# A change to a kernel

A Trainium2 kernel in raw Bass. Each change is traced through the code before it is run; then its result is given, and at the end why.

## The inputs

From the reference program:

~~~python
kernel_name = 'mk_adaln_d1_jaxref_r8_c6b569'
~~~

The reference program's inputs, by name, type and shape:

~~~text
L0_attn_x: float32 [16, 256, 256]
L0_attn_Wq: float32 [256, 256]
L0_attn_bq: float32 [256]
L0_attn_Wk: float32 [256, 256]
L0_attn_bk: float32 [256]
L0_attn_Wv: float32 [256, 256]
L0_attn_bv: float32 [256]
L0_attn_Wo: float32 [256, 256]
L0_attn_bo: float32 [256]
L0_attn_spiral_weight: float32 [16]
L0_attn_helix_rotation: float32 [256]
L0_ffn_gate_w: float32 [256, 32]
L0_ffn_wg: float32 [32, 256, 96]
L0_ffn_wu: float32 [32, 256, 96]
L0_ffn_wd: float32 [32, 96, 256]
L0_ffn_sg: float32 [256, 192]
L0_ffn_su: float32 [256, 192]
L0_ffn_sd: float32 [192, 256]
L0_c: float32 [16, 256]
L0_wmod: float32 [256, 1536]
~~~

## The kernel

This version passes the check below. Parts that the changes do not touch are left out, as marked.

~~~python
from contextlib import ExitStack
import numpy as np
import concourse.bass as bass
from concourse import mybir
F32 = mybir.dt.float32
F32R = mybir.dt.float32r
I32 = mybir.dt.int32
U32 = mybir.dt.uint32
ACT = mybir.ActivationFunctionType
ALU = mybir.AluOpType
AX = mybir.AxisListType
B, S, D = 16, 256, 256
H, DH = 16, 16
P = 128
KD = D // P
TT = S // P
HG = 4
NHG = H // HG
MG = 8
NMG = H // MG
LAG = 10
TOK = B * S
E, FE, FS, TOPK = 32, 96, 192, 6
GU = 2 * KD * FE
WCOL = GU + D
SB = 2 * P
ER = TOK + SB
EB = ER // SB
NBLK = (TOK * TOPK + E * (SB - 1)) // SB
# ... lines 30 to 35 stand in the diff
STACK_AT = (((0, 32), (16, 48)), ((0, 16), (32, 48)))
ROWS = P
BLK = 32
ROUTED = dict(sc1=1, sc=2, top=3, idx=4, idxf=5, ksum=6, keps=7, kinv=8, place=9, slotf=10)
LN_SHIFT1, LN_SCALE1, GATE1, LN_SHIFT2, LN_SCALE2, GATE2 = 0, 2, 4, 6, 8, 10
def ge(eng, sem, value):
    if value > 0:
        eng.wait_ge(sem, value)
# ... lines 44 to 48 left out
def first(batch):
    return batch.n == 0
def steps(body):
# ... lines 52 to 59 stand in the diff
            return ctx.enter_context(nc.sbuf_tensor(name, shape, dt))
        def sem(name):
            return ctx.enter_context(nc.semaphore(name))
        iota_i = sb("iota_i", [P, E], I32)
        iota = sb("iota", [P, E])
        cT_sb = sb("cT_sb", [P, KD, B])
        c_exp = sb("c_exp", [P, KD, B])
        mod = sb("mod", [P, B, 12])
# ... lines 68 to 89 left out
        h1 = sb("h1", [P, KD, S])
        h1_hi = sb("h1_hi", [P, KD, S], F32R)
        h1_lo = sb("h1_lo", [P, KD, S], F32R)
# ... lines 93 to 98 stand in the diff
        mx = sb("mx", [P, TT, H])
        nm = sb("nm", [P, NMG, TT, BLK])
        nmt = sb("nmt", [P, NMG, TT, BLK])
        nmx = sb("nmx", [P, NMG, TT, P], F32R)
        pt = sb("pt", [P, 8, TT, S])
        o_sb = sb("o_sb", [P, NHG, S])
        o_inv = sb("o_inv", [P, TT, 2, HG])
# ... lines 106 to 112 stand in the diff
        att = sb("att", [P, KD, S])
        x4 = sb("x4", [P, TT, D])
# ... lines 115 to 117 left out
        modc = sb("modc", [P, B, 6])
        modT = sb("modT", [B * 6, P])
# ... lines 120 to 126 left out
        top_i = sb("top_i", [P, TT, 8], U32)
        top_f = sb("top_f", [P, TT, 8])
        eq = sb("eq", [P, TT, E, TOPK])
        mask = sb("mask", [P, TT, E])
        ksum = sb("ksum", [P, TT])
        kinv = sb("kinv", [P, TT])
# ... lines 133 to 139 stand in the diff
        ps_m = [ctx.enter_context(nc.psum_tensor(f"ps_m{i}", [P, 2, 256], F32)) for i in range(3)]
        names = """c_loaded mod1_loaded mod2_loaded w_loaded b_loaded late_loaded ident_zero ident_done iota_done
            silu_c mod_ready mod_done mod_step rot_step trig_done wsplit bias_done sel_step
            sel_set nmx_set rest_zero consts_stored v_ones moments_set
# ... lines 144 to 147 left out
            att_ready att_evac attT_ready x1_ready  z2T_ready h2_ready
            logits g_exp_done routed eq_done mask_done
# ... lines 150 to 160 stand in the diff
        def _(sp):
            sp.dma_start(xs[:, 0], x[0].rearrange("(t p) d -> p t d", p=P)).then_inc(x_loaded[0], 16)
# ... lines 163 to 175 left out
            def step(n0, n1, n2, n3, n4, n5, n6, m):
                if m.n == 2:
                    sp.wait_ge(s["pad_set"], 2)
# ... lines 179 to 182 left out
                    sp.dma_start(modr_dram.rearrange("b (j c) -> (b j) c", c=P), modT[:]).then_inc(s["modr_stored"], 16)
                for half in range(KD):
# ... lines 185 to 197 left out
                    if half == 0 and n4:
                        sp.wait_ge(s["x1_ready"], n4.done())
                        sp.dma_start(tokens(x1_dram, n4), x1[:]).then_inc(s["x1_stored"], 16)
# ... lines 201 to 204 left out
                if n3:
# ... lines 206 to 209 left out
                    sp.dma_start(modbc[:], modr_dram[bass.ds(n3.n, 1), 0:2 * D].rearrange("a (j c) -> (a j) c", j=2)
                                 .partition_broadcast(P)).then_inc(s["bc_loaded"], 16)
                if n4:
                    sp.wait_ge(s["h2_ready"], n4.done())
                    sp.dma_start(h2_dram[:, :, bass.ds(n4.n * S, S)].rearrange("k p c -> p k c"), h2[:])\
                        .then_inc(s["h2_stored"], 16)
# ... lines 216 to 221 stand in the diff
        @block.gpsimd
        def _(pool):
            g = nc.gpsimd
            g.memset(ident[:], 0.0).then_inc(s["ident_zero"], 1)
            pool.wait_ge(s["ident_zero"], 1)
            g.affine_select(out=ident[:], in_=ident[:], compare_op=ALU.not_equal, fill=1.0, base=0,
                            pattern=[[-1, P]], channel_multiplier=1).then_inc(s["ident_done"], 1)
            g.iota(iota_i[:], pattern=[[1, E]], base=0, channel_multiplier=0).then_inc(s["iota_done"], 1)
# ... lines 230 to 234 left out
            for j, low in enumerate(lows):
                pool.wait_ge(s["sel_step"], j + 1)
                g.affine_select(out=sel_f[:], in_=sel_f[:], compare_op=ALU.not_equal, fill=1.0, base=-low,
                                pattern=[[-1, MG]], channel_multiplier=1).then_inc(s["sel_step"], 1)
            g.tensor_copy(iota[:], iota_i[:]).then_inc(s["iota_done"], 1)
            def constants():
                pool.wait_ge(s["sel_step"], len(lows) + 1)
                g.tensor_copy(sel[:], sel_f[:].unsqueeze(2).broadcast_to([P, MG, P])).then_inc(s["sel_set"], 1)
                g.memset(padt[:], 0.0).then_inc(s["pad_set"], 1)
                pool.wait_ge(s["pad_set"], 1)
                g.memset(padt[:, IDC:IDC + 1], 1.0).then_inc(s["pad_set"], 1)
                g.memset(all_m[:], 1.0).then_inc(s["masks_set"], 1)
                pool.wait_ge(s["masks_set"], 1)
                g.affine_select(out=before_m[:], in_=all_m[:], compare_op=ALU.is_gt, fill=0.0, base=0,
# ... lines 249 to 254 stand in the diff
                    ge(pool, s["rows_copied"], n.done(TT))
                    ge(pool, s["ids_put"], n.done())
                    ge(pool, s["wk_done"], n.done())
                for j, k in tiles:
                    g.indirect_dma_start(
                        out=xs_dram, out_offset=bass.IndirectOffsetOnAxis(ap=slot_u[:, n.p, j, k:k + 1], axis=0),
                        in_=rows[:, n.p, j, k], in_offset=None, bounds_check=E * ER - 1, oob_is_err=False)\
                        .then_inc(xs_stored[n.p], 16)
            def newton(m):
                ge(pool, s["seed"], m.done())
                for i in range(3):
                    ops = ((nt[:, 1], rs[:], rs[:], None), (nt[:, 1], nt[:, 1], nt[:, 0], None),
                           (nt[:, 2], nt[:, 1], None, 1.5), (rs[:], rs[:], nt[:, 2], None))
                    for j, (o, a, b, c) in enumerate(ops):
                        if i or j:
                            ge(pool, s["rstd"], m.n * 12 + 4 * i + j)
                        if c is None:
                            g.tensor_tensor(o, a, b, ALU.mult).then_inc(s["rstd"], 1)
                        else:
                            g.tensor_scalar(o, a, c, None, ALU.add).then_inc(s["rstd"], 1)
            def step(n0, n1, n2, n3, n4, n5, n6, m):
                places = [(j, k) for j in range(TT) for k in range(TOPK)]
                for i, name in enumerate(("q_evac", "k_evac")):
                    if n1:
                        pool.wait_ge(s[name], n1.done())
                        for k in range(KD):
# ... lines 281 to 293 stand in the diff
                    pool.wait_ge(s["nmean_set"], n0.done())
# ... lines 295 to 313 stand in the diff
            act.wait_ge(s["c_loaded"], 16)
            a.activation(c_exp[:], cT_sb[:], ACT.Exp, scale=-1.0).then_inc(s["silu_c"], 1)
            def affine(out, bank, scales, shifts):
                for k in range(KD):
                    ins = a.activation(out[k], bank[:, k], ACT.Identity, bias=shifts[:, k:k + 1],
                                       scale=scales[:, k:k + 1])
                return ins
            def step(n0, n1, n2, n3, n4, n5, n6, m):
# ... lines 322 to 326 left out
                for i in range(H):
                    if n5 and i in (6, 7):
# ... lines 329 to 332 left out
                        a.activation(rows[:, n5.p, j, :, 0:D], h2t[:, j].unsqueeze(1).broadcast_to([P, TOPK, D]), ACT.Copy)\
                            .then_inc(s["rows_copied"], 1)
# ... lines 335 to 358 left out
                    if n4 and i == 3:
# ... lines 360 to 362 left out
                        affine([att[:, k] for k in range(KD)], ps_m[2], mod[:, n4.n, GATE1:], gbo[:, n4.n]).then_inc(s["att_evac"], 1)
# ... lines 364 to 377 left out
                    if n4 and i == 14:
# ... lines 379 to 381 left out
                        a.activation(h2[:], ps_m[2][:], ACT.Copy).then_inc(s["h2_ready"], 1)
# ... lines 383 to 386 left out
                    if n4 and i == 0:
                        act.wait_ge(s["oF_ready"], n4.done())
                        ge(act, s["att_ready"], n4.n)
                        a.activation(o_hi[:], ps_m[2][:], ACT.Copy).then_inc(s["o_hi_ready"], 1)
# ... lines 391 to 394 left out
            def o_copy(n, half):
                act.wait_ge(s["pv_done"], n.done(NHG, 2 * half + 2))
# ... lines 397 to 402 stand in the diff
            v.memset(mv[:], 1.0).then_inc(s["moments_set"], 1)
            def silu():
                dve.wait_ge(s["silu_c"], 1)
                v.tensor_scalar(c_exp[:], c_exp[:], 1.0, None, ALU.add).then_inc(s["silu_c"], 1)
# ... lines 407 to 409 left out
                v.tensor_tensor(cT_sb[:], cT_sb[:], c_exp[:], ALU.mult).then_inc(s["silu_c"], 1)
            def rotation():
                dve.wait_ge(s["b_loaded"], 5 * 16)
                v.tensor_scalar(rot[:, 0], rot[:, 1], TWO_PI / 4, None, ALU.add).then_inc(s["rot_step"], 1)
                dve.wait_ge(s["rot_step"], 1)
                v.tensor_scalar(rot_t[:], rot[:], 1.0 / TWO_PI, ROUND, ALU.mult, ALU.add).then_inc(s["rot_step"], 1)
                dve.wait_ge(s["rot_step"], 2)
                v.tensor_scalar(rot_t[:], rot_t[:], ROUND, None, ALU.subtract).then_inc(s["rot_step"], 1)
# ... lines 418 to 422 left out
                v.scalar_tensor_tensor(out=rot[:], in0=rot_t[:], scalar=-(TWO_PI - high), in1=rot[:], op0=ALU.mult,
                                       op1=ALU.add).then_inc(s["rot_step"], 1)
                dve.wait_ge(s["rot_step"], 5)
                v.tensor_scalar(rot[:], rot[:], 3.1415925, -3.1415925, ALU.min, ALU.max).then_inc(s["rot_step"], 1)
            def weights():
                dve.wait_ge(s["w_loaded"], 64)
                v.tensor_copy(w_hi[:], w_raw[:]).then_inc(s["wsplit"], 1)
                dve.wait_ge(s["wsplit"], 1)
                v.tensor_tensor(w_lo[:], w_raw[:], w_hi[:].bitcast(F32), ALU.subtract).then_inc(s["wsplit"], 1)
            def trigonometry():
                dve.wait_ge(s["trig_done"], 1)
                v.scalar_tensor_tensor(out=trig[:, 0], in0=trig[:, 0], scalar=float(DH) ** -0.5, in1=spi[:],
                                       op0=ALU.mult, op1=ALU.mult).then_inc(s["trig_done"], 1)
                dve.wait_ge(s["trig_done"], 2)
                v.tensor_tensor(bias_s[:], bias_qk[:], trig[:], ALU.mult).then_inc(s["bias_done"], 1)
            pm = ps1[0][:].rearrange("p a c -> p (a c)")[:, 0:12 * B].rearrange("p (j b) -> p b j", b=B)
            def modulation1():
# ... lines 440 to 442 left out
                v.tensor_scalar(mod[:, :, LN_SCALE1:LN_SCALE1 + 2], mod[:, :, LN_SCALE1:LN_SCALE1 + 2], 1.0, None,
                                ALU.add).then_inc(s["mod_done"], 1)
            def modulation2():
# ... lines 446 to 448 left out
                v.tensor_scalar(mod[:, :, LN_SCALE2:LN_SCALE2 + 2], mod[:, :, LN_SCALE2:LN_SCALE2 + 2], 1.0, None,
                                ALU.add).then_inc(s["mod_step"], 1)
# ... lines 451 to 467 left out
            def moments(n0, n4, m, part):
                rows = ([(xs[:, n0.p], 0)] if n0 else []) + ([(x1, TT)] if n4 else [])
# ... lines 470 to 499 left out
                elif part == 4:
                    dve.wait_ge(s["half_v"], m.done(2, 2))
                    v.tensor_scalar(rs[:].bitcast(I32), nt[:, 2].bitcast(I32), -1.0, float(0x5F3759DF), ALU.mult,
                                    ALU.add).then_inc(s["seed"], 1)
# ... lines 504 to 513 left out
            def reduce(n2, h):
                dve.wait_ge(s["scores1"], n2.done(H, h + 1))
                v.tensor_reduce(mx[:, :, h], ps1[h % 2][:], axis=AX.X, op=ALU.max).then_inc(s["max_done"], 1)
            def negate_max(n, g, part):
                heads = mx[:, :, MG * g:MG * g + MG]
                hi, lo = nm[:, g, :, 0:MG], nm[:, g, :, MG:2 * MG]
                if part == 0:
                    ge(dve, s["nmx_set"], 2)
                    dve.wait_ge(s["max_done"], n.done(H, MG * g + MG))
                    v.tensor_scalar(hi.bitcast(F32R), heads, -1.0, None, ALU.mult).then_inc(s["nm_hi"], 1)
                elif part == 1:
                    dve.wait_ge(s["nm_hi"], n.done(NMG, g + 1))
                    v.scalar_tensor_tensor(out=lo.bitcast(F32R), in0=heads, scalar=-1.0, in1=hi, op0=ALU.mult,
                                           op1=ALU.subtract).then_inc(s["nm_lo"], 1)
# ... lines 528 to 535 left out
            def normalise(n, half, part):
                bank = ps_m[1 - half][:].rearrange("p t (a g c) -> p t a g c", a=2, g=HG)
                if part == 0:
                    dve.wait_ge(s["oT_ready"], n.done(2, half + 1))
                    v.reciprocal(o_inv[:], bank[:, :, :, :, DH]).then_inc(s["o_recip"], 1)
                else:
# ... lines 542 to 544 left out
                    for i in range(TT):
                        ins = v.tensor_tensor(out[:, i], bank[:, i, :, :, 0:DH].rearrange("p a g c -> p (a g) c"),
                                              o_inv[:, i].rearrange("p a g -> p (a g)").unsqueeze(2)
                                              .broadcast_to([P, 2 * HG, DH]), ALU.mult)
# ... lines 549 to 555 stand in the diff
                    v.tensor_scalar(sc1[:], g_exp[:], 1.0, None, ALU.add).then_inc(s["routed"], 1)
                if i == 1:
                    dve.wait_ge(s["routed"], n5.done(len(ROUTED), ROUTED["sc1"]))
# ... lines 559 to 585 left out
                if i == 7:
                    v.tensor_reduce(ksum[:], top[:, :, 0:TOPK], axis=AX.X, op=ALU.add).then_inc(s["routed"], 1)
                if i == 8:
                    dve.wait_ge(s["routed"], n5.done(len(ROUTED), ROUTED["ksum"]))
                    v.tensor_scalar(kinv[:], ksum[:], 1e-20, None, ALU.add).then_inc(s["routed"], 1)
# ... lines 591 to 600 left out
                if i == 11:
                    bank = ps_m[0][:].rearrange("p a c -> p (a c)")
# ... lines 603 to 607 left out
                if i == 12:
                    bank = ps_m[0][:].rearrange("p a c -> p (a c)")
                    dve.wait_ge(s["rb_done"], n5.done())
                    v.tensor_tensor(run[:], bank[:, TT * E:(TT + 1) * E], run[:], ALU.add).then_inc(s["rank_used"], 1)
# ... lines 612 to 622 left out
                if i == 17:
                    ge(dve, s["rows_copied"], n5.done(TT))
                    dve.wait_ge(s["routed"], n5.done(len(ROUTED), ROUTED["slotf"]))
                    v.tensor_copy(slot_u[:, n5.p], slot_f[:]).then_inc(s["slots_ready"], 1)
            def step(n0, n1, n2, n3, n4, n5, n6, m):
                for h in range(H):
# ... lines 629 to 641 left out
                    if n4 and h == 5:
# ... lines 643 to 646 left out
                        v.tensor_tensor(x1[:], ps_m[2][:], x4[:], ALU.add).then_inc(s["x1_ready"], 1)
# ... lines 648 to 653 left out
                    if first(m) and h == 7:
                        silu()
                        rotation()
                        modulation1()
# ... lines 658 to 667 stand in the diff
                        v.tensor_copy(run[:], base[:]).then_inc(s["base_set"], 1)
                    if n4 and h == 11:
                        ge(dve, s["z2T_ready"], n4.n)
                        ge(dve, s["rows_copied"], n4.n * TT)
# ... lines 672 to 695 left out
                    if n2 and h == 15:
                        negate_max(n2, 1, 0)
# ... lines 698 to 703 stand in the diff
            pm = ps1[0][:].rearrange("p a c -> p (a c)")
            def modulate(j0, j1):
                for j in range(j0, j1):
                    for k in range(KD):
                        ins = t.matmul(pm[:, j * B:(j + 1) * B], wmod_sb[:, k, j * P:(j + 1) * P], cT_sb[:, k],
# ... lines 709 to 720 left out
            def use(bank, evacuated, value):
                if last[bank]:
                    pe.wait_ge(*last[bank])
                last[bank] = s[evacuated], value
                return ps_m[bank]
# ... lines 726 to 763 left out
            def project(n1, i, name, bank):
# ... lines 765 to 767 left out
                bank = use(bank, f"{name}_evac", n1.done())
# ... lines 769 to 777 left out
            def transpose_heads(n, half):
                pe.wait_ge(s["o_evac"], n.done(2, half + 1))
                bank = use(1 - half, "o_norm", n.done(2, half + 1))
# ... lines 781 to 785 left out
            def step(n0, n1, n2, n3, n4, n5, n6, m):
                for i in range(H):
                    if n2:
                        scores1(n2, i)
                    if n4 and i == 2:
                        pe.wait_ge(s["o_lo_ready"], n4.done())
                        bank = use(2, "att_evac", n4.done())
# ... lines 793 to 807 left out
                    if m.n == 1 and i == 13:
                        pe.wait_ge(s["mod_done"], 2)
                        t.transpose(ps1[1][0:B * 6].rearrange("p a c -> p (a c)")[:, 0:P],
                                    modc[:].rearrange("p b j -> p (b j)"), ident[:]).then_inc(s["modT_ready"], 1)
                    if n1 and i == 10:
                        project(n1, 2, "v", 0)
                    if n0 and i == 12:
                        pe.wait_ge(s["z_ready"], n0.done())
                        transposes(use(1, "h1_ready", n0.done()), z).then_inc(s["zT_ready"], 1)
# ... lines 817 to 820 left out
                    if n4 and i == 0:
                        pe.wait_ge(s["o_norm"], n4.done(2))
                        transposes(use(2, "o_lo_ready", n4.done()), o_n).then_inc(s["oF_ready"], 1)
                    if n3 and i == 3:
                        pv(n3, 1)
                    if n4 and i == 4:
                        pe.wait_ge(s["att_evac"], n4.done())
                        transposes(use(2, "x1_ready", n4.done()), att).then_inc(s["attT_ready"], 1)
                    if n3 and i == 9:
                        transpose_heads(n3, 0)
                    if n5 and i == 6:
                        pe.wait_ge(s["mask_done"], n5.done())
                        ge(pe, s["masks_set"], 2)
                        bank = use(0, "rank_used", n5.done())[:].rearrange("p a c -> p (a c)")
# ... lines 835 to 840 left out
                    if n4 and i == 13:
                        pe.wait_ge(s["h2t_ready"], n4.done())
                        transposes(use(2, "h2_ready", n4.done()), h2t).then_inc(s["z2T_ready"], 1)
                    if n3 and i == 14:
                        transpose_heads(n3, 1)
                    if n4 and i == 15:
                        pe.wait_ge(s["h2_ready"], n4.done())
                        bank = use(2, "g_exp_done", n4.done())
                        ge(pe, s["late_loaded"], 32)
                        for j in range(TT):
                            for k in range(KD):
                                ins = t.matmul(bank[:, 0, j * E:(j + 1) * E], h2[:, k, j * P:(j + 1) * P], gw[:, k],
                                               start=k == 0, stop=k == KD - 1)
                        ins.then_inc(s["logits"], 1)
# ... lines 855 to 861 stand in the diff
            return ctx.enter_context(nc.sbuf_tensor(name, shape, dt))
        def sem(name):
# ... lines 864 to 870 stand in the diff
        wd_s = sb("wd_s", [P, 2, 2, D], F32R)
        xin = sb("xin", [P, XB, TT, RW])
        x_hi = sb("x_hi", [P, 2, KD, SB], F32R)
        x_lo = sb("x_lo", [P, 2, KD, SB], F32R)
        iw = sb("iw", [P, IB, TT, 2], U32)
        sg = sb("silu_g", [FE, 2, SB])
        a32 = sb("act32", [FE, 2, SB])
# ... lines 878 to 895 stand in the diff
            n = int(np.prod(shape[1:]))
            part = flat[0:shape[0], taken[0]:taken[0] + n].bitcast(dt)
# ... lines 898 to 903 left out
        yk = carve([P, 3, TT, TOPK * D])
# ... lines 905 to 908 left out
        gated = carve([P, 2, TT, D])
        o_sb = carve([P, 2, TT, D])
# ... lines 911 to 924 stand in the diff
        yk_loaded = [sem(f"yk_loaded{i}") for i in range(3)]
        out_stored = [sem(f"out_stored{i}") for i in range(2)]
        block = ctx.enter_context(nc.Block())
        def group_of(e):
            return [e0 <= e < e1 for e0, e1 in GROUPS].index(True)
        def expert(e):
            return wres[:, bass.ds(e, 1)].rearrange("p a (h c) -> p (a h) c", h=2)
        @block.sync
        def _(sp):
            def weights(g):
# ... lines 935 to 945 stand in the diff
                    sp.wait_ge(pads_stored[j % PB], 16 * (j // PB + 1))
                ge(sp, s["xT_ready"], j - XB + 1)
# ... lines 948 to 962 stand in the diff
            sp.wait_ge(s["gucp_done"], N)
            sp.wait_ge(s["wdcp_done"], N)
            sp.dma_start(ws[:], wall[E:E + 2].rearrange("j p c -> p j c"))\
                .then_inc(s["ws_loaded"], 16)
            def load_h(n):
                ge(sp, s["xlo_done"], N + n - 1)
                sp.dma_start(h_in[:, n % 2], h2_dram[:, :, n * S:(n + 1) * S].rearrange("k p c -> p k c"))\
# ... lines 970 to 972 left out
            for i in range(YB):
                sp.wait_ge(y_stored[i], 16 * TT * ((N - i + YB - 1) // YB))
            for n in range(B):
                ge(sp, s["out_ready"], n - 2)
                sp.dma_start(yk[:, n % 3], yk_dram[n * S * TOPK:(n + 1) * S * TOPK]
                             .rearrange("(i q k) c -> q i (k c)", q=P, k=TOPK)).then_inc(yk_loaded[n % 3], 16)
                sp.dma_start(x1[:, n % 3], x1_dram[n].rearrange("(i q) c -> q i c", q=P)).then_inc(yk_loaded[n % 3], 16)
                sp.dma_start(gb[:, n % 3], modr_dram[n, 2 * D:3 * D].partition_broadcast(P))\
                    .then_inc(yk_loaded[n % 3], 16)
                if n + 2 < B:
                    load_h(n + 2)
            for i in range(2):
                sp.wait_ge(out_stored[i], 16 * (B // 2))
# ... lines 986 to 995 stand in the diff
                for i in range(TT):
                    g.indirect_dma_start(out=yk_dram,
                                         out_offset=bass.IndirectOffsetOnAxis(
                                             ap=iw[:, c % IB, i, 0:1], axis=0),
                                         in_=y_sb[:, c % YB, i], in_offset=None, bounds_check=TOK * TOPK - 1,
                                         oob_is_err=False).then_inc(y_stored[c % YB], 16)
# ... lines 1002 to 1009 left out
            for n in range(B):
# ... lines 1011 to 1013 left out
                g.tensor_tensor(gated[:, n % 2], acc[:, n % 2], gb[:, n % 3].unsqueeze(1).broadcast_to([P, TT, D]),
                                ALU.mult).then_inc(s["t_gated"], 1)
                pool.wait_ge(s["t_gated"], n + 1)
                ge(pool, out_stored[n % 2], 16 * (n // 2))
                g.tensor_tensor(o_sb[:, n % 2], gated[:, n % 2], x1[:, n % 3], ALU.add).then_inc(s["out_ready"], 1)
        @block.scalar
        def _(act):
            a = nc.scalar
# ... lines 1022 to 1030 stand in the diff
                split_hi(e0, e1 - e0)
            for u in range(2):
                split_next(u)
            def x_high(j):
                act.wait_ge(s["xT_ready"], j + 1)
                ge(act, s["gu_ready"], j - 1)
                a.activation(x_hi[:, j % 2], ps_x[j % 2][:], ACT.Copy).then_inc(s["xhi_done"], 1)
# ... lines 1038 to 1047 left out
            for b in range(N + 2):
                if b < N:
                    act.wait_ge(s["gu_ready"], b + 1)
                    ge(act, s["act_done"], b - 1)
                    a.activation(sg[:, b % 2], ps_gu[b % 2][0:FE, 0], ACT.Silu).then_inc(s["silu_done"], 1)
                if b + 2 < N:
                    x_high(b + 2)
                if b < N:
                    act.wait_ge(s["act_done"], b + 1)
                    ge(act, s["down_done"], b - 1)
                    a.activation(a_hi[:, b % 2], a32[:, b % 2], ACT.Copy).then_inc(s["ahi_done"], 1)
# ... lines 1059 to 1064 left out
            a.activation(gu_s[:, :, 0], ws[:, :, 0:GU], ACT.Copy).then_inc(s["w_hi_done"], 1)
            a.activation(wd_s[0:FE, :, 0], ws[0:FE, :, GU:WCOL], ACT.Copy).then_inc(s["w_hi_done"], 1)
            def h_high(n):
                act.wait_ge(h_loaded[n % 2], 16 * (n // 2 + 1))
                ge(act, s["gu_ready"], N + 2 * (n - 1))
                a.activation(x_hi[:, n % 2], h_in[:, n % 2], ACT.Copy).then_inc(s["xhi_done"], 1)
# ... lines 1071 to 1075 left out
            for n in range(B):
                for r in range(2):
                    c = 2 * n + r
                    act.wait_ge(s["gu_ready"], N + c + 1)
                    ge(act, s["act_done"], N + c - 1)
                    a.activation(sg[:, r], ps_gu[r][0:FE, 0], ACT.Silu).then_inc(s["silu_done"], 1)
                for r in range(2):
                    act.wait_ge(s["act_done"], N + 2 * n + r + 1)
                    ge(act, s["down_done"], N + n)
                    a.activation(a_hi[:, r], a32[:, r], ACT.Copy).then_inc(s["ahi_done"], 1)
                if n + 2 < B:
                    h_high(n + 2)
                if n >= 2:
                    store(n - 2)
            store(B - 2)
            store(B - 1)
# ... lines 1092 to 1125 stand in the diff
                                wres[:, e0:e0 + n, 0:WCOL], ALU.subtract).then_inc(s["w_lo_done"], 1)
            def split_next(u):
                e0, e1 = SPLITS[u]
# ... lines 1129 to 1135 left out
            def gu_copy(j, e):
                ge(dve, s["gu_ready"], j - 1)
                v.tensor_copy(gu_s[:, j % 2], expert(e)[:, :, 0:GU]).then_inc(s["gucp_done"], 1)
            def x_low(j):
                dve.wait_ge(s["xhi_done"], j + 1)
                v.tensor_tensor(x_lo[:, j % 2], ps_x[j % 2][:], x_hi[:, j % 2].bitcast(F32), ALU.subtract)\
                    .then_inc(s["xlo_done"], 1)
# ... lines 1143 to 1149 stand in the diff
                gu_copy(j, e_of[j])
                x_low(j)
                take(j)
            for b in range(N):
                if b + 2 < N:
                    e_of.append(which(b + 2))
                    ge(dve, s["w_lo_done"], splits_of(min(b + 2, E - 1)))
                    gu_copy(b + 2, e_of[b + 2])
                dve.wait_ge(s["silu_done"], b + 1)
                v.tensor_tensor(a32[:, b % 2], ps_gu[b % 2][0:FE, 1], sg[:, b % 2], ALU.mult).then_inc(s["act_done"], 1)
# ... lines 1160 to 1162 left out
                dve.wait_ge(s["ahi_done"], b + 1)
                ge(dve, s["down_done"], b - 1)
                v.tensor_tensor(a_lo[:, b % 2], a32[:, b % 2], a_hi[:, b % 2].bitcast(F32), ALU.subtract)\
                    .then_inc(s["alo_done"], 1)
# ... lines 1167 to 1169 left out
            dve.wait_ge(s["w_hi_done"], len(SPLITS) + 2)
            v.tensor_tensor(gu_s[:, :, 1], ws[:, :, 0:GU], gu_s[:, :, 0].bitcast(F32), ALU.subtract)\
                .then_inc(s["w_lo_done"], 1)
            v.tensor_tensor(wd_s[0:FE, :, 1], ws[0:FE, :, GU:WCOL], wd_s[0:FE, :, 0].bitcast(F32), ALU.subtract)\
                .then_inc(s["w_lo_done"], 1)
            def h_low(n):
                dve.wait_ge(s["xhi_done"], N + n + 1)
                v.tensor_tensor(x_lo[:, n % 2], h_in[:, n % 2], x_hi[:, n % 2].bitcast(F32), ALU.subtract)\
                    .then_inc(s["xlo_done"], 1)
# ... lines 1179 to 1193 left out
            for n in range(B):
                for r in range(2):
                    dve.wait_ge(s["silu_done"], N + 2 * n + r + 1)
                    dve.wait_ge(s["alo_done"], N + 2 * n - 1 + r if n else N)
                    v.tensor_tensor(a32[:, r], ps_gu[r][0:FE, 1], sg[:, r], ALU.mult).then_inc(s["act_done"], 1)
                for r in range(2):
                    dve.wait_ge(s["ahi_done"], N + 2 * n + r + 1)
                    v.tensor_tensor(a_lo[:, r], a32[:, r], a_hi[:, r].bitcast(F32), ALU.subtract)\
                        .then_inc(s["alo_done"], 1)
# ... lines 1203 to 1206 left out
            combine(B - 1)
        @block.tensor
        def _(pe):
            t = nc.tensor
            def products(out, pairs, start=True, stop=True):
                terms = [(a, b) for (ah, al), (bh, bl) in pairs for a, b in ((ah, bh), (ah, bl), (al, bh))]
# ... lines 1213 to 1222 stand in the diff
                for k in range(KD):
                    for i in range(TT):
                        ins = t.transpose(ps_x[j % 2][:, k, i * P:(i + 1) * P], xin[:, j % XB, i, k * P:(k + 1) * P],
                                          ident[:])
                ins.then_inc(s["xT_ready"], 1)
            def gate_up(b):
                pe.wait_ge(s["xlo_done"], b + 1)
# ... lines 1230 to 1236 left out
                ins.then_inc(s["gu_ready"], 1)
            def down(c):
                pe.wait_ge(s["alo_done"], c + 1)
# ... lines 1240 to 1255 left out
            pe.wait_ge(s["w_lo_done"], len(SPLITS) + 2)
            pe.wait_ge(s["y_done"], N)
            def shared_up(n):
                pe.wait_ge(s["xlo_done"], N + n + 1)
                for r in range(2):
# ... lines 1261 to 1266 left out
                    ins.then_inc(s["gu_ready"], 1)
            def shared_down(n):
                pe.wait_ge(s["alo_done"], N + 2 * n + 2)
# ... lines 1270 to 1281 left out
def program(nc, x, cT, wmod, wqT, wkT, wvT, woT, bq, bk, bv, bo, spiral, helix, gate_w, wall, out):
    h2_dram = nc.dram_tensor("h2_scratch", [KD, P, TOK], F32, kind="Internal").ap()
    x1_dram = nc.dram_tensor("x1_scratch", [B, S, D], F32, kind="Internal").ap()
    modr_dram = nc.dram_tensor("modr_scratch", [B, 6 * P], F32, kind="Internal").ap()
    xs_dram = nc.dram_tensor("xs_scratch", [E * ER + SB, RW], F32, kind="Internal").ap()
    yk_dram = nc.dram_tensor("yk_scratch", [TOK * TOPK, D], F32, kind="Internal").ap()
    with ExitStack() as ctx:
        ident = ctx.enter_context(nc.sbuf_tensor("ident", [P, P], F32))
# ... lines 1290 to 1298 stand in the diff
    a = {k.removeprefix("L0_"): np.asarray(v) for k, v in inputs.items()}
    def halves(vector):
# ... lines 1301 to 1309 left out
    wall = np.concatenate([columns(a["ffn_wg"], a["ffn_sg"]), columns(a["ffn_wu"], a["ffn_su"]),
# ... lines 1311 to 1326 left out
~~~

## The check

Each version is built for the chip and then run in the instruction-level simulator with its race detector on. The run must end, and the outputs must be finite and agree with the reference within bounds. A version can fail by a data race, a semaphore race, a deadlock, NaN or inf, wrong values, a read of memory that it has not written, or a refusal by the build. The simulator fills memory that was never written with NaN and refuses most reads of bytes that still belong to an earlier tile. The race detector takes semaphore waits and drains, with what follows from them, as order. Queue order serves between TensorE's matmuls and transposes, except in the row-tile case below; on another engine it does not order a compute instruction's write after an earlier compute instruction's read, whatever the distance. It also counts as data races, when nothing orders them, two engines on one PSUM bank and 32-partition quadrant, reads included; two matmuls from different row tiles of one tiling mode into one bank and quadrant; and two Pool instructions in which different Q7 cores both read or both write the same 16 partitions, the cores being counted from each operand's start partition. A wait on an engine's compute instruction covers its earlier compute instructions. Most reads of SBUF or PSUM bytes last written under another tensor's name are refused, padding included.

## Change 1, to the kernel above

~~~diff
--- before.py
+++ after.py
@@ -30,6 +30,8 @@
 RW = 264
 IDC, WKC = D, D + 1
 EPS = 1e-5
+PB = 8
+PADS_SOON = 14
 TWO_PI = float(2 * np.pi)
 ROUND = 12582912.0
 NORM1 = 4
@@ -52,8 +54,13 @@
     for t in range(-1, B + 5):
         batches = [Batch(n, n // 2, n % 2) if 0 <= n < B else None for n in range(t + 1, t - 6, -1)]
         body(*batches, Batch(t + 1, None, None))
+def store_pad(sp, e, pad_at, padt, xs_dram, pads_stored):
+    at = sp.value_load(pad_at[0:1, e:e + 1], min_val=e * ER, max_val=e * ER + TOK)
+    ge(sp, pads_stored[e % PB], 16 * (e // PB))
+    sp.dma_start(xs_dram[bass.ds(at, SB)].rearrange("(i q) c -> q i c", q=P),
+                 padt[:].unsqueeze(1).broadcast_to([P, TT, RW])).then_inc(pads_stored[e % PB], 16)
 def attention(nc, x, cT, wmod, wqT, wkT, wvT, woT, bq, bk, bv, bo, spiral, helix, gate_w, h2_dram, x1_dram, modr_dram,
-              xs_dram, ident, padt, base, run):
+              xs_dram, ident, padt, base, run, tab, pad_at, xs_stored, pads_stored):
     ctx = ExitStack()
     with ctx:
         def sb(name, shape, dt=F32):
@@ -93,6 +100,8 @@
         qk = sb("qk", [P, 2, KD, S])
         qk_hi = [[sb(f"qk_hi{i}{k}", [P, S], F32R) for k in range(KD)] for i in range(2)]
         qk_lo = [[sb(f"qk_lo{i}{k}", [P, S], F32R) for k in range(KD)] for i in range(2)]
+        rows = sb("rows", [P, 2, TT, TOPK, RW])
+        slot_u = sb("slot_u", [P, 2, TT, TOPK], U32)
         q_st = sb("q_st", [P, 2, H, S], F32R)
         k_st = sb("k_st", [P, 2, H, S], F32R)
         v_aug = sb("v_aug", [P, 2, TT, H, 2 * DH])
@@ -106,7 +115,6 @@
         o_n = sb("o_n", [P, TT, D])
         o_hi = sb("o_hi", [P, KD, S], F32R)
         o_lo = sb("o_lo", [P, KD, S], F32R)
-        rows = sb("rows", [P, 2, TT, TOPK, RW])
         sel_f = sb("sel_f", [P, MG])
         wmod_sb = pt.rearrange("p a b c -> p (a b c)")[:, 0:KD * 6 * D].rearrange("p (k n) -> p k n", k=KD)
         gbo = sb("gbo", [P, B, 2])
@@ -133,7 +141,16 @@
         rb = sb("rb", [P, TT, E])
         place = sb("place", [P, TT, E, TOPK])
         slot_f = sb("slot_f", [P, TT, TOPK])
-        slot_u = sb("slot_u", [P, 2, TT, TOPK], U32)
+        one_e = sb("one_e", [P, E])
+        blk_i = sb("blk_i", [P, 1], I32)
+        blk = sb("blk", [P, 1])
+        cnt = sb("cnt", [P, E])
+        nb = sb("nb", [P, E])
+        cum = sb("cum", [P, E])
+        past = sb("past", [P, E])
+        nbp = sb("nbp", [P, E])
+        ex = sb("ex", [P, 2])
+        tabf = sb("tabf", [P, 2])
         ps1 = [ctx.enter_context(nc.psum_tensor(f"ps1_{i}", [P, TT, S], F32)) for i in range(2)]
         ps2 = [ctx.enter_context(nc.psum_tensor(f"ps2_{i}", [P, TT, S], F32)) for i in range(2)]
         ps_o = ctx.enter_context(nc.psum_tensor("ps_o", [P, 2, S], F32))
@@ -150,11 +167,11 @@
             wk_done rank_ready rb_done rank_used slots_ready
             x4_loaded x1_stored h2_stored
             modT_ready modT_done modr_stored bc_loaded h2t_half h2t_ready base_set masks_set rows_set
-            rows_copied ids_put pad_set""".split()
+            rows_copied ids_put pad_set
+            one_set blk_set sched tabT_ready tab_ready""".split()
         s = {n: sem(n) for n in names}
         x_loaded = [sem(f"x_loaded{i}") for i in range(2)]
         stacked = [[sem(f"stacked{i}{m}") for m in range(KD)] for i in range(2)]
-        xs_stored = [sem(f"xs_stored{i}") for i in range(2)]
         block = ctx.enter_context(nc.Block())
         STACK_LOADS = 16 * 2 * 4
         @block.sync
@@ -216,6 +233,10 @@
             def tokens(dram, n):
                 return dram[bass.ds(n.n, 1)].rearrange("a (t p) d -> p (a t) d", p=P)
             steps(step)
+            sp.wait_ge(s["tab_ready"], 1)
+            for e in range(PADS_SOON):
+                store_pad(sp, e, pad_at, padt, xs_dram, pads_stored)
+            sp.wait_ge(s["tab_ready"], 2)
             sp.wait_ge(s["consts_stored"], 16)
             sp.wait_ge(s["x1_stored"], 16 * B)
             sp.wait_ge(s["h2_stored"], 16 * B)
@@ -249,6 +270,10 @@
                                 pattern=[[1, P]], channel_multiplier=-1).then_inc(s["masks_set"], 1)
                 g.memset(rows[:, :, :, :, D:RW], 0.0).then_inc(s["rows_set"], 1)
                 pool.wait_ge(s["rows_set"], 1)
+                g.memset(one_e[:], 1.0).then_inc(s["one_set"], 1)
+                g.iota(blk_i[:], pattern=[[0, 1]], base=0, channel_multiplier=1).then_inc(s["blk_set"], 1)
+                pool.wait_ge(s["blk_set"], 1)
+                g.tensor_copy(blk[:], blk_i[:]).then_inc(s["blk_set"], 1)
             def scatter(n, tiles):
                 if tiles[0] == (0, 0):
                     ge(pool, s["slots_ready"], n.done())
@@ -281,13 +306,13 @@
                             ins = g.tensor_tensor(qk_lo[i][k][:], qk[:, i, k], qk_hi[i][k][:].bitcast(F32), ALU.subtract)
                         ins.then_inc(s["qk_split"], 1)
                     if n6:
-                        scatter(n6, places[0:1] if i == 0 else places[1:5])
+                        scatter(n6, places[4:5] if i == 0 else places[5:7])
                 if n5:
                     ge(pool, xs_stored[n5.p], n5.pair * 16 * TT * TOPK)
                     g.iota(rows[:, n5.p, :, :, IDC:IDC + 1].bitcast(I32), pattern=[[P * TOPK, TT], [1, TOPK], [0, 1]],
                            base=n5.n * S * TOPK, channel_multiplier=TOPK).then_inc(s["ids_put"], 1)
                 if n6:
-                    scatter(n6, places[5:7])
+                    scatter(n6, places[7:8])
                 if n0 or n4:
                     newton(m)
                 if n0:
@@ -295,19 +320,17 @@
                     pool.wait_ge(s["rstd"], m.done(12))
                     g.tensor_tensor(zb[:], nmean[:], rs[:, 0:TT], ALU.mult).then_inc(s["zb_ready"], 1)
                 if n6:
-                    scatter(n6, places[7:9])
+                    scatter(n6, places[8:12])
                 if n0:
                     pool.wait_ge(s["h1_ready"], n0.done())
                     ge(pool, s["v_ready"], n0.n)
                     g.tensor_tensor(h1_lo[:], h1[:], h1_hi[:].bitcast(F32), ALU.subtract)\
                         .then_inc(s["h1_lo_ready"], 1)
-                if n6:
-                    scatter(n6, places[9:12])
+                if n5:
+                    scatter(n5, places[0:4])
                 if m.n == 1:
                     constants()
             steps(step)
-            for i in range(2):
-                pool.wait_ge(xs_stored[i], B // 2 * 16 * TT * TOPK)
         @block.scalar
         def _(act):
             a = nc.scalar
@@ -397,6 +420,9 @@
                 ge(act, s["oT_ready"], n.n * 2 + half - 1)
                 a.activation(o_sb[:, 2 * half:2 * half + 2], ps_o[:], ACT.Copy).then_inc(s["o_evac"], 1)
             steps(step)
+            act.wait_ge(s["tabT_ready"], 1)
+            act.wait_ge(s["tab_ready"], 1)
+            a.activation(tab[:].rearrange("p a c -> p (a c)"), ps_m[0][0:1, 0], ACT.Copy).then_inc(s["tab_ready"], 1)
         @block.vector
         def _(dve):
             v = nc.vector
@@ -549,7 +575,7 @@
                     ins.then_inc(s["o_norm"], 1)
             ROUTE_BEFORE = {0: 0, 1: 2, 2: 4, 4: 6}
             ROUTE_AFTER = {0: (1,), 1: (3,), 3: (5,), 4: (7,), 5: (8,), 6: (9,), 7: (10,), 8: (11, 12, 13), 9: (15,),
-                           14: (16,), 15: (17,)}
+                           12: (16,), 13: (17,)}
             def route(n5, i):
                 if i == 0:
                     dve.wait_ge(s["g_exp_done"], n5.done())
@@ -658,10 +684,10 @@
                         weights()
                         trigonometry()
                     if m.n == 1 and h == 7:
+                        for st in (q_st, k_st):
+                            v.memset(st[64:P].bitcast(F32), 0.0).then_inc(s["rest_zero"], 1)
                         v.memset(v_aug[:], 1.0).then_inc(s["v_ones"], 1)
                         modulation2()
-                        for st in (q_st, k_st):
-                            v.memset(st[64:P].bitcast(F32), 0.0).then_inc(s["rest_zero"], 1)
                         dve.wait_ge(s["iota_done"], 2)
                         v.tensor_scalar(base[:], iota[:], float(ER), None, ALU.mult).then_inc(s["base_set"], 1)
                         dve.wait_ge(s["base_set"], 1)
@@ -698,6 +724,35 @@
                     for part in ROUTE_AFTER.get(h, ()) if n5 else ():
                         route(n5, part)
             steps(step)
+            dve.wait_ge(s["rank_used"], B)
+            v.tensor_copy(pad_at[:], run[0:1]).then_inc(s["tab_ready"], 1)
+            v.tensor_tensor(cnt[:], run[:], base[:], ALU.subtract).then_inc(s["sched"], 1)
+            dve.wait_ge(s["sched"], 1)
+            v.tensor_scalar(nb[:], cnt[:], 1.0 / SB, (SB - 1.0) / SB - 0.498, ALU.mult, ALU.add)\
+                .then_inc(s["sched"], 1)
+            dve.wait_ge(s["sched"], 2)
+            v.tensor_scalar(nb[:], nb[:], ROUND, None, ALU.add).then_inc(s["sched"], 1)
+            dve.wait_ge(s["sched"], 3)
+            v.tensor_scalar(nb[:], nb[:], ROUND, 1.0, ALU.subtract, ALU.max).then_inc(s["sched"], 1)
+            dve.wait_ge(s["sched"], 4)
+            dve.wait_ge(s["one_set"], 1)
+            v.tensor_tensor_scan(out=cum[:], data0=one_e[:], data1=nb[:], initial=0.0, op0=ALU.mult, op1=ALU.add)\
+                .then_inc(s["sched"], 1)
+            dve.wait_ge(s["sched"], 5)
+            dve.wait_ge(s["blk_set"], 2)
+            v.tensor_scalar(past[:], cum[:], blk[:, 0:1], None, ALU.is_le).then_inc(s["sched"], 1)
+            dve.wait_ge(s["sched"], 6)
+            v.tensor_reduce(ex[:, 0:1], past[:], axis=AX.X, op=ALU.add).then_inc(s["sched"], 1)
+            v.tensor_tensor(nbp[:], past[:], nb[:], ALU.mult).then_inc(s["sched"], 1)
+            dve.wait_ge(s["sched"], 8)
+            v.tensor_reduce(ex[:, 1:2], nbp[:], axis=AX.X, op=ALU.add).then_inc(s["sched"], 1)
+            dve.wait_ge(s["sched"], 9)
+            v.scalar_tensor_tensor(out=tabf[:, 1:2], in0=ex[:, 0:1], scalar=float(EB), in1=ex[:, 1:2], op0=ALU.mult,
+                                   op1=ALU.subtract).then_inc(s["sched"], 1)
+            v.tensor_scalar(tabf[:, 0:1], ex[:, 0:1], E - 1.0, None, ALU.min).then_inc(s["sched"], 1)
+            dve.wait_ge(s["sched"], 11)
+            v.tensor_scalar(tabf[:, 1:2], tabf[:, 1:2], blk[:, 0:1], float(E * EB), ALU.add, ALU.min)\
+                .then_inc(s["sched"], 1)
         @block.tensor
         def _(pe):
             t = nc.tensor
@@ -855,7 +910,12 @@
                     if n2 and i == 15:
                         pv(n2, 0)
             steps(step)
-def ffn(nc, wall, h2_dram, x1_dram, modr_dram, xs_dram, yk_dram, ident, padt, base, run, out):
+            pe.wait_ge(s["sched"], 12)
+            bank = use(0, "tab_ready", 2)
+            for i in range(2):
+                ins = t.transpose(bank[0:1, 0, i * P:(i + 1) * P], tabf[:, i:i + 1], ident[:])
+            ins.then_inc(s["tabT_ready"], 1)
+def ffn(nc, wall, h2_dram, x1_dram, modr_dram, xs_dram, yk_dram, ident, padt, tab, pad_at, xs_stored, pads_stored, out):
     ctx = ExitStack()
     with ctx:
         def sb(name, shape, dt=F32):
@@ -864,7 +924,7 @@
             return ctx.enter_context(nc.semaphore(name))
         GROUPS = [(0, 2), (2, 4)] + [(e, e + 4) for e in range(4, E, 4)]
         SPLITS = [(e, e + 2) for e in range(0, 8, 2)] + [(e, e + 1) for e in range(8, E)]
-        XB, YB, IB, PB = 4, 3, 8, 8
+        XB, YB, IB = 4, 3, 8
         N = NBLK
         wres = sb("wres", [P, E, 2 * WCOL])
         gu_s = sb("gu_s", [P, 2, 2, GU], F32R)
@@ -878,18 +938,6 @@
         a_hi = sb("a_hi", [FE, 2, SB], F32R)
         a_lo = sb("a_lo", [FE, 2, SB], F32R)
         y_sb = sb("y_sb", [P, YB, TT, D])
-        one_e = sb("one_e", [P, E])
-        blk_i = sb("blk_i", [P, 1], I32)
-        blk = sb("blk", [P, 1])
-        cnt = sb("cnt", [P, E])
-        nb = sb("nb", [P, E])
-        cum = sb("cum", [P, E])
-        past = sb("past", [P, E])
-        nbp = sb("nbp", [P, E])
-        ex = sb("ex", [P, 2])
-        tabf = sb("tabf", [P, 2])
-        tab = sb("tab", [1, 2, P], I32)
-        pad_at = sb("pad_at", [1, E], I32)
         flat = wres[:].rearrange("p e c -> p (e c)")
         taken = [0]
         def carve(shape, dt=F32):
@@ -911,14 +959,11 @@
         ps_x = [ctx.enter_context(nc.psum_tensor(f"ps_x{i}", [P, KD, SB], F32)) for i in range(2)]
         ps_gu = [ctx.enter_context(nc.psum_tensor(f"ps_gu{i}", [P, 2, SB], F32)) for i in range(2)]
         ps_y = [ctx.enter_context(nc.psum_tensor(f"ps_y{i}", [P, TT, D], F32)) for i in range(2)]
-        ps_t = ctx.enter_context(nc.psum_tensor("ps_t", [P, 2, P], F32))
-        names = """one_set blk_set sched tabT_ready tab_ready
-            w_hi_done w_lo_done xT_ready xhi_done xlo_done gu_ready silu_done act_done ahi_done alo_done
+        names = """w_hi_done w_lo_done xT_ready xhi_done xlo_done gu_ready silu_done act_done ahi_done alo_done
             gucp_done wdcp_done down_done y_done iw_done
             ws_loaded t_pair t_acc t_comb t_gated out_ready""".split()
         s = {n: sem(n) for n in names}
         w_loaded = [sem(f"w_loaded{i}") for i in range(len(GROUPS))]
-        pads_stored = [sem(f"pads_stored{i}") for i in range(PB)]
         x_loaded = [sem(f"x_loaded{i}") for i in range(XB)]
         y_stored = [sem(f"y_stored{i}") for i in range(YB)]
         h_loaded = [sem(f"h_loaded{i}") for i in range(2)]
@@ -935,11 +980,6 @@
                 e0, e1 = GROUPS[g]
                 sp.dma_start(wres[:, e0:e1, WCOL:2 * WCOL], wall[e0:e1].rearrange("j p c -> p j c"))\
                     .then_inc(w_loaded[g], 16)
-            def pad(e):
-                at = sp.value_load(pad_at[0:1, e:e + 1], min_val=e * ER, max_val=e * ER + TOK)
-                sp.dma_start(xs_dram[bass.ds(at, SB)].rearrange("(i q) c -> q i c", q=P),
-                             padt[:].unsqueeze(1).broadcast_to([P, TT, RW]))\
-                    .then_inc(pads_stored[e % PB], 16)
             def load(j):
                 at = sp.value_load(tab[0:1, 1, j:j + 1], min_val=0, max_val=E * EB)
                 if j < E:
@@ -948,15 +988,16 @@
                 ge(sp, s["iw_done"], j - XB + 1)
                 sp.dma_start(xin[:, j % XB], xs_dram[bass.ds(at * SB, SB)].rearrange("(i q) c -> q i c", q=P))\
                     .then_inc(x_loaded[j % XB], 16)
-            for g in range(3):
+            for g in range(2):
                 weights(g)
-            sp.wait_ge(s["tab_ready"], 2)
-            for e in range(3):
-                pad(e)
+            for i in range(2):
+                sp.wait_ge(xs_stored[i], B // 2 * 16 * TT * TOPK)
             for j in range(N):
-                if j + 3 < E:
-                    pad(j + 3)
                 load(j)
+                if j == 0:
+                    weights(2)
+                if j + PADS_SOON < E:
+                    store_pad(sp, j + PADS_SOON, pad_at, padt, xs_dram, pads_stored)
                 for g, (e0, e1) in enumerate(GROUPS):
                     if e0 == j + 8:
                         weights(g)
@@ -986,10 +1027,6 @@
         @block.gpsimd
         def _(pool):
             g = nc.gpsimd
-            g.memset(one_e[:], 1.0).then_inc(s["one_set"], 1)
-            g.iota(blk_i[:], pattern=[[0, 1]], base=0, channel_multiplier=1).then_inc(s["blk_set"], 1)
-            pool.wait_ge(s["blk_set"], 1)
-            g.tensor_copy(blk[:], blk_i[:]).then_inc(s["blk_set"], 1)
             def scatter(c):
                 pool.wait_ge(s["y_done"], c + 1)
                 pool.wait_ge(s["iw_done"], c + 1)
@@ -1022,9 +1059,6 @@
             def split_hi(e0, n):
                 a.activation(wres[:, e0:e0 + n, 0:WCOL].bitcast(F32R), wres[:, e0:e0 + n, WCOL:2 * WCOL], ACT.Copy)\
                     .then_inc(s["w_hi_done"], 1)
-            act.wait_ge(s["tabT_ready"], 1)
-            a.activation(tab[:].rearrange("p a c -> p (a c)"), ps_t[0:1].rearrange("p a c -> p (a c)"), ACT.Copy)\
-                .then_inc(s["tab_ready"], 1)
             def split_next(u):
                 e0, e1 = SPLITS[u]
                 act.wait_ge(w_loaded[group_of(e0)], 16)
@@ -1092,34 +1126,6 @@
         @block.vector
         def _(dve):
             v = nc.vector
-            v.tensor_tensor(cnt[:], run[:], base[:], ALU.subtract).then_inc(s["sched"], 1)
-            v.tensor_copy(pad_at[:], run[0:1]).then_inc(s["tab_ready"], 1)
-            dve.wait_ge(s["sched"], 1)
-            v.tensor_scalar(nb[:], cnt[:], 1.0 / SB, (SB - 1.0) / SB - 0.498, ALU.mult, ALU.add)\
-                .then_inc(s["sched"], 1)
-            dve.wait_ge(s["sched"], 2)
-            v.tensor_scalar(nb[:], nb[:], ROUND, None, ALU.add).then_inc(s["sched"], 1)
-            dve.wait_ge(s["sched"], 3)
-            v.tensor_scalar(nb[:], nb[:], ROUND, 1.0, ALU.subtract, ALU.max).then_inc(s["sched"], 1)
-            dve.wait_ge(s["sched"], 4)
-            dve.wait_ge(s["one_set"], 1)
-            v.tensor_tensor_scan(out=cum[:], data0=one_e[:], data1=nb[:], initial=0.0, op0=ALU.mult, op1=ALU.add)\
-                .then_inc(s["sched"], 1)
-            dve.wait_ge(s["sched"], 5)
-            dve.wait_ge(s["blk_set"], 2)
-            v.tensor_scalar(past[:], cum[:], blk[:, 0:1], None, ALU.is_le).then_inc(s["sched"], 1)
-            dve.wait_ge(s["sched"], 6)
-            v.tensor_reduce(ex[:, 0:1], past[:], axis=AX.X, op=ALU.add).then_inc(s["sched"], 1)
-            v.tensor_tensor(nbp[:], past[:], nb[:], ALU.mult).then_inc(s["sched"], 1)
-            dve.wait_ge(s["sched"], 8)
-            v.tensor_reduce(ex[:, 1:2], nbp[:], axis=AX.X, op=ALU.add).then_inc(s["sched"], 1)
-            dve.wait_ge(s["sched"], 9)
-            v.scalar_tensor_tensor(out=tabf[:, 1:2], in0=ex[:, 0:1], scalar=float(EB), in1=ex[:, 1:2], op0=ALU.mult,
-                                   op1=ALU.subtract).then_inc(s["sched"], 1)
-            v.tensor_scalar(tabf[:, 0:1], ex[:, 0:1], E - 1.0, None, ALU.min).then_inc(s["sched"], 1)
-            dve.wait_ge(s["sched"], 11)
-            v.tensor_scalar(tabf[:, 1:2], tabf[:, 1:2], blk[:, 0:1], float(E * EB), ALU.add, ALU.min)\
-                .then_inc(s["sched"], 1)
             def split_lo(e0, n, done):
                 dve.wait_ge(s["w_hi_done"], done)
                 v.tensor_tensor(wres[:, e0:e0 + n, WCOL:2 * WCOL], wres[:, e0:e0 + n, WCOL:2 * WCOL],
@@ -1143,7 +1149,6 @@
             def take(j):
                 dve.wait_ge(x_loaded[j % XB], 16 * (j // XB + 1))
                 v.tensor_copy(iw[:, j % IB], xin[:, j % XB, :, IDC:WKC + 1].bitcast(U32)).then_inc(s["iw_done"], 1)
-            dve.wait_ge(s["tab_ready"], 2)
             dve.wait_ge(s["w_lo_done"], 2)
             e_of = [which(0), which(1)]
             for j in range(2):
@@ -1213,10 +1218,6 @@
                 for i, (a, b) in enumerate(terms):
                     ins = t.matmul(out, a, b, start=start and i == 0, stop=stop and i == len(terms) - 1)
                 return ins
-            pe.wait_ge(s["sched"], 12)
-            for i in range(2):
-                ins = t.transpose(ps_t[0:1, i], tabf[:, i:i + 1], ident[:])
-            ins.then_inc(s["tabT_ready"], 1)
             def transpose_x(j):
                 pe.wait_ge(x_loaded[j % XB], 16 * (j // XB + 1))
                 ge(pe, s["xlo_done"], j - 1)
@@ -1290,9 +1291,14 @@
         padt = ctx.enter_context(nc.sbuf_tensor("padt", [P, RW], F32))
         base = ctx.enter_context(nc.sbuf_tensor("base", [P, E], F32))
         run = ctx.enter_context(nc.sbuf_tensor("run", [P, E], F32))
+        tab = ctx.enter_context(nc.sbuf_tensor("tab", [1, 2, P], I32))
+        pad_at = ctx.enter_context(nc.sbuf_tensor("pad_at", [1, E], I32))
+        xs_stored = [ctx.enter_context(nc.semaphore(f"xs_stored{i}")) for i in range(2)]
+        pads_stored = [ctx.enter_context(nc.semaphore(f"pads_stored{i}")) for i in range(PB)]
         attention(nc, x, cT, wmod, wqT, wkT, wvT, woT, bq, bk, bv, bo, spiral, helix, gate_w, h2_dram, x1_dram,
-                  modr_dram, xs_dram, ident, padt, base, run)
-        ffn(nc, wall, h2_dram, x1_dram, modr_dram, xs_dram, yk_dram, ident, padt, base, run, out)
+                  modr_dram, xs_dram, ident, padt, base, run, tab, pad_at, xs_stored, pads_stored)
+        ffn(nc, wall, h2_dram, x1_dram, modr_dram, xs_dram, yk_dram, ident, padt, tab, pad_at, xs_stored, pads_stored,
+            out)
 def kernel(**inputs):
     import concourse.bacc as bacc
     from concourse.bass_utils import run_bass_kernel_spmd
~~~

### Trace

1. Diff in order.
 a. Constants `PB = 8`, `PADS_SOON = 14`.
 b. `store_pad` becomes a module function over `pad_at`, `padt`, `xs_dram`, `pads_stored`.
 c. `rows` and `slot_u` are allocated earlier, after `qk_lo`; the schedule tiles (`one_e` to `tabf`) move into attention.
 d. Five semaphores move to attention; `xs_stored` and `pads_stored` move to `program`.
 e. SP stores 14 pads after the attention steps and waits `tab_ready`.
 f. Pool: `one_e`, `blk` set in `constants`; scatter slices shift, the first four going to `n5`; the closing wait on `xs_stored` leaves.
 g. ACT copies `tab` out of `ps_m[0]`; DVE computes the table after its steps; PE transposes `tabf` into bank 0.
 h. DVE route parts 16 and 17 move to heads 12 and 13; the `st` memsets go ahead of the `v_aug` one.
 i. FFN: `ps_t` and the schedule leave; SP loads two weight groups, waits `xs_stored`, then loads blocks and the other pads.

2. Scatter coverage. `n5` gets `places[0:4]`; in the next step the same batch is `n6` and gets 4:5, 5:7, 7:8 and 8:12. That is 4+1+2+1+4 = 12 = TT*TOPK, each once. The calls sit outside `if n1`, so the final steps run them. Last trip t=20: n6 = 15, n5 = None, so batch 15 finishes there. First trip: n5 = 0 at t=4, n6 = 0 at t=5. The count 8·16·12 = 1536 per parity matches the SP wait.

3. Can the earlier scatter read unfinished data? Its first tile is (0, 0), so it waits `slots_ready`, `rows_copied`, `ids_put` and `wk_done` for the batch. The later slices follow on Pool. Closed.

4. Can that wait deadlock? Pool at the end of step t waits for DVE route 17 at head 13 of step t. That needs `rows_copied` (ACT i = 6, 7) and rank from PE i = 6. Pool's own inputs to that step, `ids_put`, `newton`, `zb` and `h1_lo`, are issued before the scatter. `constants()` comes after it, but only at m.n == 1, where n5 is None. No printed line closes a cycle; routes 13 to 16 are left out in part, and their order relative to each other is unchanged.

5. Reuse of `rows[p]` and `slot_u[p]`. The iota for n5 waits `xs_stored[n5.p] >= n5.pair*192`. Batch n5-2 was `n6` one step earlier, so all 12 of its scatters are already issued. For n5 = 4: pair 2, 384, from batches 0 and 2. Batch n5 adds to that semaphore only after this wait, so the value is not borrowed. The `slot_u` write waits `rows_copied`; the ACT wait ahead of that copy is left out and unchanged, and scatters are now only issued sooner.

6. Schedule inputs. `run` is final at `dve.wait_ge(s["rank_used"], B)`, with 16 increments from route 12. `base` was set in step m.n == 1 under `base_set` waits. `one_e` is behind `one_set >= 1`, `blk` behind `blk_set >= 2`, `padt` behind `pad_set >= 2`, which SP waits at m.n == 2. Each chained DVE operation waits the running `sched` value 1 to 11; the two without a wait between them (cnt/pad_at, ex/nbp, the two `tabf` columns) write different bytes and read finished ones.

7. Bank 0. `use(0, "tab_ready", 2)` first waits the previous `last[0]`. The last user by trace order is rank for batch 15 at t=19 (`transpose_heads` half 1 ended at t=17), hence `rank_used >= 16`. Route 12 is the increment, and route 11's reads precede it on DVE. Output `bank[0:1, 0, i*P:(i+1)*P]` is one partition, 128 fp32, within one 2 KiB bank. The second transpose may clear written bits, but the Trainium skill's PSUM page says clearing touches bits, not data, and nothing accumulates here. ACT reads 256 values after `tabT_ready`; `tab` has 2·128. Legal shapes, written bytes.

8. Semaphore `tab_ready`. DVE adds 1 after `pad_at`; ACT waits 1 before adding its own. SP's wait for 1 can therefore be met by DVE alone, and the wait for 2 needs both. SP waits 2 before leaving the block, so the block end puts `tab` before FFN readers; removing the DVE wait on `tab_ready` there is covered.

9. Pad semaphores. In attention e = 8..13 wait 16 on slots 0..5, then add. FFN j = 0: `load(0)` waits 16 on slot 0, already observed by SP before pad 8 went out, so pad 8 cannot fake it. `store_pad(14)` waits 16 on slot 6. Middle: j = 2 issues pad 16 after 32 on slot 0; `load(8)` waits 32. Last: j = 17 issues pad 31 after 48 on slot 7; `load(31)` waits 64. Block j < E holds an expert at most j because `nb` is at least 1, so its pad is waited.

10. Pads alongside scatters. Does pad e hit a row that a batch 15 scatter still writes? Slots of expert e lie below run[e]; the pad covers run[e] to run[e]+255. Its top is e*ER + TOK + SB = (e+1)*ER, so it stays inside the expert. The bytes are disjoint. Were the detector to take an indirect write as the whole tensor, this would be flagged; the earlier code already keeps several unwaited scatters and dynamic pads beside loads in flight, which suggests real addresses. Some doubt remains.

11. Suppose scatters were still in flight when attention ends, its memory being freed. SBUF origin is the same for attention tiles and `wres`. Per expert `wres` has 1280·4 = 5120 B. Before the `xs_stored` waits SP loads groups 0 and 1 only, experts 0..3, i.e. bytes below 20480. `split_next(0)`, `split_next(1)` also stay in experts 0..3.

12. Where does `rows` start? Printed tiles before it: iota pair 256, cT and c_exp 256, mod 768, h1 with halves 6144, qk 4096, qk_hi 4096, qk_lo 4096: 19712 B. The left-out lines 68 to 89 add more; 768 B are enough, and `xs` alone (two slots of [TT, D]) is 4096 and the raw and split weights are larger still, though their exact places are not printed. So `rows` very likely begins past 20480.

13. Its end: `rows` is 25344 B. After it come q_st 32768, k_st 32768, v_aug 8192, pt 16384 and others, over 94000 B; within 224 KiB `rows` and `slot_u` thus end below about 135000, under 163840, where `gu_s` begins. So the early `gu_copy` writes miss them. `weights(2)`, bytes 20480 to 40960, follows the `xs_stored` waits, and later splits wait their loads. `load(0)` is likewise behind both waits.

14. Other changes. Does `weights(2)` after `load(0)` starve anyone? `load(0)` waits only pad 0, long issued. `XB` waits start at j = 4. The reordered `st` memsets touch partitions 64 up and keep the two `rest_zero` increments. PSUM in attention stays 2+2+1+3 = 8 banks; FFN loses one. SBUF growth in attention is about 2 KiB; the total cannot be formed.

15. Weighing. No certain fault. The riskiest access looked at is the scatter's read of `rows` beside early FFN loads; `sp.wait_ge(xs_stored[i], ...)` ahead of `weights(2)` together with the placement of `rows` keeps them apart. Residual doubts are the hidden offset and the pads beside scatters in DRAM. The forecast is a pass.

Verdict before the run: it passes the check (chance of passing: 77 in 100).

### Result

The version passed the check. It also gave the right result on a Trainium2 chip.

## Why change 1 passed

A near version failed with a semaphore race:

~~~text
SemaphoreRace: SP (I-26302) waits for semaphore $102 pads_stored0 >= 16, which can be met by SP (I-604) (incremented it to 16) and also by SP (I-716) (incremented it to 32): on hardware the wait may pass after either.
~~~

From that version to this one:

~~~diff
--- before.py
+++ after.py
@@ -57,4 +57,5 @@
 def store_pad(sp, e, pad_at, padt, xs_dram, pads_stored):
     at = sp.value_load(pad_at[0:1, e:e + 1], min_val=e * ER, max_val=e * ER + TOK)
+    ge(sp, pads_stored[e % PB], 16 * (e // PB))
     sp.dma_start(xs_dram[bass.ds(at, SB)].rearrange("(i q) c -> q i c", q=P),
                  padt[:].unsqueeze(1).broadcast_to([P, TT, RW])).then_inc(pads_stored[e % PB], 16)
~~~

The early pads are where it could break. `for e in range(PADS_SOON)` issues 14 stores over `PB = 8` semaphores, so pads 8 to 13 reuse slots 0 to 5. No `load` has yet waited on those slots. `ge(sp, pads_stored[e % PB], 16 * (e // PB))` makes pad 8 wait for 16 on slot 0, which only pad 0 can give. SP has therefore seen pad 0 land before pad 8 can add, and `load(0)`'s wait for 16 is met by pad 0 alone.

The near version lacks that line. Its message names `pads_stored0 >= 16`, met by I-604 (to 16) or I-716 (to 32). These are likely pads 0 and 8, and the wait is likely `load(0)`'s.

In the kernel before the change, `pad(j + 3)` ran just ahead of `load(j)`. Pad e + 8 was issued at j = e + 5, after `load(e)` had waited on that slot.

The rule comes from the message: two increments must not both be able to meet one wait, unless the one that the wait does not count is ordered after the wait or after the increments that it counts. The Trainium skill's DMA page gives the chip's side: engines finish independently, so two DMAs in flight on one semaphore can fill the count before the first has landed.

The trace in hindsight. Step 9 decided it: "already observed by SP before pad 8 went out" is the order that the near version lacks. Its counts hold on recount: 16 on slot 6 for pad 14, 32 on slot 0 for pad 16 and for `load(8)`, 48 on slot 7 for pad 31, and 64 for `load(31)`.



Step 12 rested on left-out lines for where `rows` starts: 19712 B are printed and 768 more are needed to reach 20480. Step 4 rested partly on left-out route parts, and step 10 on a guess about how indirect writes are tracked. The pass settles all three for the checker: no race on `rows`, no deadlock, and no race between pads and scatters. Step 15 ranked `rows` as the riskiest access, although the near version failed on the pads.

To carry over. When DMAs that rotate over a few semaphores are issued further ahead than the number of semaphores, check that each reuse of a slot is ordered after the slot's earlier full count, or after the wait for that count. A consumer's wait on that slot that comes only after the reuse does not do this.
